# A change to a kernel

A Trainium2 kernel in Tile for eight cores. Each change is traced through the code before it is run; then its result is given, and at the end why.

## The inputs

From the reference program:

~~~python
kernel_name = 'mk_vit_tower_d1_tok_img512_r4_4118a8'
~~~

The reference program's inputs, by name, type and shape, before any split over the cores:

~~~text
x: bfloat16 [64, 3, 176, 208]
L0_tok_W: bfloat16 [128, 768]
L0_tok_b: bfloat16 [128]
L0_tok_cls_token: bfloat16 [1, 1, 128]
L0_tok_pos_emb: bfloat16 [1, 144, 1]
L0_attn_Wq: bfloat16 [128, 128]
L0_attn_Wk: bfloat16 [128, 128]
L0_attn_Wv: bfloat16 [128, 128]
L0_attn_Wb: bfloat16 [8, 128]
L0_attn_mixing: bfloat16 [8, 128]
L0_attn_Wd: bfloat16 [128, 128]
L0_attn_bd: bfloat16 [128]
L0_ffn_gate_w: bfloat16 [16, 128]
L0_ffn_expert_bias: bfloat16 [16]
L0_ffn_shared_gate_up: bfloat16 [256, 128]
L0_ffn_shared_down: bfloat16 [128, 128]
L0_ffn_expert_gate_up: bfloat16 [16, 256, 128]
L0_ffn_expert_down: bfloat16 [16, 128, 128]
~~~

## The kernel

This version passes the check below.

~~~python
import contextlib
import concourse.bass as bass
import concourse.tile as tile
from concourse import mybir
from concourse.libnrt import PhysicalAddress, get_dma_mask_from_physical
from concourse.replica_groups import logical_to_physical_core_id
BF = mybir.dt.bfloat16
HF = mybir.dt.float16
F32 = mybir.dt.float32
AF = mybir.ActivationFunctionType
ALU = mybir.AluOpType
NB = 8
L = 144
NT = NB * L
D = 128
NE = 16
SHIFT = 48.0
ZLO, ZHI = 1e-25, 1e30
WLO, WHI = 3.4e-4, 2980.0
def input_shard_spec():
    return {"x": (("core_a", "core_b", "hbm"), None, None, None)}
def kernel(tc, ins, outs):
    nc = tc.nc
    ins = {k: v[:] for k, v in ins.items()}
    out = outs[0][:]
    x = ins["x"]
    PE, ACT, DVE, POOL = nc.tensor, nc.scalar, nc.vector, nc.gpsimd
    def toks(ap, c, j):
        return ap[:, 384 * c:384 * c + 384].rearrange("p (a j) -> p j a", j=3)[:, j]
    with tc.sbuf_pool(name="const", bufs=1) as cp, \
         tc.sbuf_pool(name="big", bufs=1) as big, \
         tc.sbuf_pool(name="work", bufs=2) as wk, \
         tc.tile_pool(name="dram", bufs=1, space=bass.MemoryType.DRAM) as dr, \
         contextlib.ExitStack() as late:
        embs = contextlib.ExitStack()
        emb = embs.enter_context(tc.sbuf_pool(name="emb", bufs=1))
        ACT.preload_act_table_set("natural_log_exp_and_others")
        ident = cp.tile([128, 128], BF, name="ident")
        DVE.memset(ident[:], 0.0)
        POOL.affine_select(out=ident[:], in_=ident[:], pattern=[[-1, 128]], compare_op=ALU.not_equal,
                           fill=1.0, base=0, channel_multiplier=1)
        krem = big.tile([128, NB, 32], HF, name="krem")
        vw = big.tile([128, NB, 8, 32], HF, name="vw")
        vwr = big.tile([128, NB, 8, 32], HF, name="vwr")
        wz = big.tile([128, NB, 8, 8], HF, name="wz")
        wzr = big.tile([128, NB, 8, 8], HF, name="wzr")
        DVE.memset(krem[:].rearrange("p b s -> p (b s)").bitcast(mybir.dt.uint32), 0)
        for t in (vw, vwr, wz, wzr):
            DVE.memset(t[:].rearrange("p b h s -> p (b h s)").bitcast(mybir.dt.uint32), 0)
        Wt = emb.tile([128, 784], BF, name="Wt")
        nc.sync.dma_start(out=Wt[:, 0:768], in_=ins["L0_tok_W"])
        wqkv = cp.tile([128, 3, 128], BF, name="wqkv")
        vec = cp.tile([4, 128], BF, name="vec")
        X = emb.tile([128, 2, 11, 416], BF, name="X")
        def xload(blk, seq):
            for i in range(12):
                j, c = i // 3, i % 3
                seq[i % len(seq)].dma_start(
                    out=X[32 * j + 8 * c:32 * j + 8 * c + 8, blk],
                    in_=x[blk * 4 + j, c].rearrange("(pw p1h p1l) w -> p1h pw (p1l w)", p1h=8, p1l=2))
        xload(0, [ACT, nc.sync, POOL])
        for r, n in enumerate((ins["L0_tok_b"].unsqueeze(0), ins["L0_tok_cls_token"][0],
                               ins["L0_attn_bd"].unsqueeze(0), ins["L0_attn_bd"].unsqueeze(0))):
            ACT.dma_start(out=vec[r:r + 1], in_=n)
        xload(1, [nc.sync, POOL])
        wd = cp.tile([128, 128], BF, name="wd")
        wsm = cp.tile([32, 128], BF, name="wsm")
        pos = cp.tile([1, L], BF, name="pos")
        ebias = cp.tile([128, NE], BF, name="ebias")
        for i, n in enumerate(("L0_attn_Wq", "L0_attn_Wk", "L0_attn_Wv")):
            nc.sync.dma_start(out=wqkv[:, i], in_=ins[n])
        nc.sync.dma_start(out=wsm[0:8], in_=ins["L0_attn_Wb"])
        nc.sync.dma_start(out=wsm[8:16], in_=ins["L0_attn_mixing"])
        nc.sync.dma_start(out=wsm[16:32], in_=ins["L0_ffn_gate_w"])
        nc.sync.dma_start(out=wd[:], in_=ins["L0_attn_Wd"])
        nc.sync.dma_start(out=pos[:], in_=ins["L0_tok_pos_emb"][0].rearrange("n o -> o n"))
        nc.sync.dma_start(out=ebias[:], in_=ins["L0_ffn_expert_bias"].unsqueeze(0).to_broadcast([128, NE]))
        WguT = big.tile([128, NE + 1, 256], BF, name="WguT")
        WdnT = big.tile([128, NE + 1, 128], BF, name="WdnT")
        egu = ins["L0_ffn_expert_gate_up"].rearrange("e f d -> (e f) d")
        edn = ins["L0_ffn_expert_down"].rearrange("e d f -> (e d) f")
        nc.sync.dma_start_transpose(out=WguT[:, NE], in_=ins["L0_ffn_shared_gate_up"])
        nc.sync.dma_start_transpose(out=WdnT[:, NE], in_=ins["L0_ffn_shared_down"])
        for i in range(4):
            nc.sync.dma_start_transpose(out=WguT[:, 4 * i:4 * i + 4].rearrange("p a b -> p (a b)"), in_=egu[1024 * i:1024 * i + 1024])
            nc.sync.dma_start_transpose(out=WdnT[:, 4 * i:4 * i + 4].rearrange("p a b -> p (a b)"), in_=edn[512 * i:512 * i + 512])
        IC = cp.tile([128, 2, 128], BF, name="IC")
        POOL.tensor_copy(out=IC[:, 0], in_=ident[:])
        POOL.tensor_scalar(out=IC[:, 1], in0=ident[:], scalar1=-1.0 / 128, scalar2=None, op0=ALU.add)
        ones = cp.tile([128, 128], BF, name="ones")
        POOL.memset(ones[:], 1.0 / 128)
        one1 = cp.tile([1, L], BF, name="one1")
        POOL.memset(one1[:], 1.0)
        cst = cp.tile([128, 2], F32, name="cst")
        POOL.memset(cst[:, 0:1], 1e-5)
        POOL.memset(cst[:, 1:2], -SHIFT)
        zini = cp.tile([1, 4, 32], BF, name="zini")
        POOL.memset(zini[:], 1.0)
        POOL.memset(zini[:, :, 0:8], 0.0)
        Sel = cp.tile([128, 4, 2, 4, 32], BF, name="Sel")
        bm = cp.tile([128, 4], F32, name="bm")
        hT = big.tile([128, NB, L], HF, name="hT")
        hTf = hT[:].rearrange("p b l -> p (b l)")
        xn = big.tile([128, 4, 304], HF, name="xn")
        POOL.memset(xn[:, :, 288:304], 0.0)
        qmA = big.tile([128, 4, 8, 288], HF, name="qmA")
        kT = big.tile([128, NB, L], HF, name="kT")
        ctxn = big.tile([128, 2, NT], HF, name="ctxn")
        x2 = big.tile([128, NT], HF, name="x2")
        gts = {}
        wexa = big.tile([128, 80], F32, name="wexa")
        zrs = big.tile([128, 2, L], F32, name="zrs")
        zh = big.tile([128, 2, 2, L], BF, name="zh")
        okz = big.tile([128, 2, L], BF, name="okz")
        okw = big.tile([128, 80], BF, name="okw")
        one1c = cp.tile([128, 1], BF, name="one1c")
        POOL.memset(one1c[:], 1.0)
        flag = cp.tile([1, 2], mybir.dt.int32, name="flag")
        gTs = big.tile([NE, 3, 128, 3], HF, name="gTs")
        gdr = dr.tile([3, NE, 384], HF, name="gdr")
        psS = contextlib.ExitStack()
        psA = contextlib.ExitStack()
        ps = psA.enter_context(tc.psum_pool(name="ps", bufs=1, side="left"))
        pss = psS.enter_context(tc.psum_pool(name="pss", bufs=1, side="right"))
        live = {}
        def mm(shape, dt=F32, pad=0):
            t = mm_(shape, dt)
            for _ in range(pad):
                PE.matmul(t[:].rearrange("p a b -> p (a b)") if len(shape) == 3 else t[:], lhsT=ident[:],
                          rhs=mixrep[:, 0], start=True, stop=True)
            return t
        def mm_(shape, dt=F32):
            if "psL" in live:
                return fbank("u", shape, dt)
            return ps.tile(shape, dt, name="mm", tag="mm", bufs=4)
        def sp():
            return pss.tile([128, 2, 512], F32, name="S", tag="S", bufs=2)
        warm = ps.tile([128, 128], F32, name="warm", tag="mm", bufs=4)
        for _ in range(26):
            PE.matmul(warm[:], lhsT=ident[:], rhs=ident[:], start=True, stop=True)
        Wp = emb.tile([128, 32, 128], BF, name="Wp")
        Wr = emb.tile([128, 32, 4, 32], BF, name="Wr")
        DVE.memset(Wr[:, :, :, 24:32].rearrange("p s j k -> p (s j) k"), 0.0)
        wsrc = Wt[:, 0:768].rearrange("d (p1h p1l p2 c) -> d (p1l p2) c p1h", p1h=8, p1l=2, p2=16)
        for half in range(2):
            hs = slice(16 * half, 16 * half + 16)
            for j in range(4):
                DVE.tensor_copy(out=Wr[:, hs, j, 0:24].rearrange("d s (c p) -> d s c p", c=3), in_=wsrc[:, hs])
        for q in range(4):
            pw_ = mm([128, 8, 128], BF)
            for j in range(8):
                PE.transpose(pw_[:, j], Wr[:, q * 8 + j].rearrange("p r k -> p (r k)"), ident[:])
            DVE.tensor_copy(out=Wp[:, q * 8:q * 8 + 8], in_=pw_[:])
        vcol = cp.tile([128, 4], F32, name="vcol")
        def vcols():
            pv_ = mm([128, 4], BF)
            PE.transpose(pv_[:, 0:4], vec[:], ident[0:4, 0:4])
            DVE.tensor_copy(out=vcol[:], in_=pv_[:])
            DVE.tensor_copy(out=hT[:, :, 0], in_=vcol[:, 1:2].to_broadcast([128, NB]))
        def embed(blk):
            if blk == 1:
                st = [mm([128, 143])[:] for _ in range(4)]
            else:
                sa, sb = sp(), sp()
                st = [sa[:, 0, 0:143], sa[:, 1, 0:143], sb[:, 0, 0:143], sb[:, 1, 0:143]]
            for s in range(32):
                p1l, p2 = s // 16, s % 16
                for j in range(4):
                    rhs = X[32 * j:32 * j + 24, blk].rearrange("p pw (l ph q) -> p l q pw ph", l=2, q=16)[:, p1l, p2]
                    PE.matmul(st[j], lhsT=Wp[32 * j:32 * j + 24, s], rhs=rhs,
                              start=(s == 0), stop=(s == 31), tile_position=(32 * j, 0))
            if blk == 0:
                vcols()
            for j in range(4):
                dst = hT[:, 4 * blk + j, 1:L]
                if j % 2:
                    DVE.tensor_scalar(out=dst, in0=st[j], scalar1=vcol[:, 0:1], scalar2=None, op0=ALU.add)
                else:
                    ACT.activation(out=dst, in_=st[j], func=AF.Identity, bias=vcol[:, 0:1])
        POOL.tensor_copy(out=Sel[:].rearrange("p j g h i -> p j (g h) i"),
                        in_=ident[:].rearrange("p (j r) -> p j r", j=4)[:, :, 0:8].unsqueeze(3).to_broadcast([128, 4, 8, 32]))
        wqT = cp.tile([128, 3, 128], BF, name="wqT")
        wsT = cp.tile([128, 32], F32, name="wsT")
        wsTb = cp.tile([128, 32], BF, name="wsTb")
        wvb = cp.tile([128, 136], BF, name="wvb")
        mixrep = cp.tile([128, 8, 288], BF, name="mixrep")
        wdp = cp.tile([128, 8, 32], BF, name="wdp")
        POOL.memset(wdp[:], 0.0)
        wdT = cp.tile([128, 2, 2, 128], HF, name="wdT")
        def weights():
            pq_ = mm([128, 4, 128], BF)
            for i in range(3):
                PE.transpose(pq_[:, i], wqkv[:, i], ident[:])
            PE.transpose(pq_[:, 3, 0:32], wsm[:], ident[0:32, 0:32])
            DVE.tensor_copy(out=wqT[:], in_=pq_[:, 0:3])
            DVE.tensor_copy(out=wvb[:, 0:128], in_=pq_[:, 2])
            DVE.tensor_copy(out=wvb[:, 128:136], in_=pq_[:, 3, 0:8])
            DVE.tensor_copy(out=wsT[:], in_=pq_[:, 3, 0:32])
            DVE.tensor_copy(out=wsTb[:], in_=pq_[:, 3, 0:32])
            for h in range(0, 8, 4):
                DVE.tensor_copy(out=mixrep[:, h:h + 4], in_=wsTb[:, 8 + h:12 + h].unsqueeze(2).to_broadcast([128, 4, 288]))
            DVE.tensor_reduce(out=bm[:], in_=ident[:].rearrange("p (j r) -> p j r", j=4)[:, :, 0:16], axis=mybir.AxisListType.X, op=ALU.add)
        def wd_prep():
            POOL.tensor_copy(out=wdp[:, :, 0:16], in_=wd[:].rearrange("p (h i) -> p h i", i=16))
            POOL.tensor_copy(out=wdp[:, 0, 16:17], in_=vcol[:, 2:3])
            pd_ = mm([128, 2, 256])
            for g in range(2):
                PE.matmul(pd_[:, g], lhsT=wdp[:, 4 * g:4 * g + 4].rearrange("p a b -> p (a b)"),
                          rhs=IC[:].rearrange("p a b -> p (a b)"), start=True, stop=True)
            DVE.tensor_copy(out=wdT[:].rearrange("p g c d -> p (g c d)"), in_=pd_[:].rearrange("p g c -> p (g c)"))
        qms, Es, Ers = {}, {}, {}
        def ln1(key, lhs_rhs, pad=0):
            hc = mm([128, 288], pad=pad)
            for n, (a, b) in enumerate(lhs_rhs):
                PE.matmul(hc[:], lhsT=a, rhs=b, start=(n == 0), stop=(n == len(lhs_rhs) - 1))
            sq = wk.tile([128, 288], BF, name="sq", bufs=3)
            ACT.activation(out=sq[:], in_=hc[:], func=AF.Square)
            if key[0] == "j" and key[1] > 1:
                hs = wk.tile([128, 288], HF, name="hs", bufs=3)
                DVE.tensor_copy(out=hs[:], in_=hc[:])
                hc = hs
            live[key] = [hc, sq]
        def ln2(key, pad=0):
            var = mm([128, 288], pad=pad)
            PE.matmul(var[:], lhsT=ones[:], rhs=live[key][1][:], start=True, stop=True)
            rs = wk.tile([128, 288], F32, name="rs")
            ACT.activation(out=rs[:], in_=var[:], func=AF.Ln, bias=cst[:, 0:1])
            live[key].append(rs)
        def ln3(key, dst):
            hc, _, rs = live.pop(key)
            ACT.activation(out=rs[:], in_=rs[:], func=AF.Exp, scale=-0.5)
            DVE.tensor_tensor(out=dst, in0=hc[:], in1=rs[:], op=ALU.mult)
        def xq(q):
            return xn[:, q, 0:288]
        def A1(q):
            ln1(("a", q), [(IC[:, 1], hTf[:, q * 288:q * 288 + 288])])
        def A2(q):
            ln2(("a", q))
        def A3(q):
            ln3(("a", q), xq(q))
        def A4(q):
            pq = mm([128, 288])
            PE.matmul(pq[:], lhsT=wqT[:, 0], rhs=xq(q), start=True, stop=True)
            pk = mm([128, 288])
            PE.matmul(pk[:], lhsT=wqT[:, 1], rhs=xq(q), start=True, stop=True)
            qs = wk.tile([128, 288], HF, name="qs")
            DVE.tensor_copy(out=qs[:], in_=pq[:])
            DVE.tensor_copy(out=kT[:, 2 * q:2 * q + 2].rearrange("p b l -> p (b l)"), in_=pk[:])
            live["k", q] = pk
            qms[q] = qmA[:, q]
            live["q", q] = qs
        def K(q):
            pk = live.pop(("k", q))
            ACT.copy(out=krem[:, 2 * q:2 * q + 2, 0:16], in_=pk[:].rearrange("p (b l) -> p b l", b=2)[:, :, 128:144])
        def A5(q, h):
            DVE.tensor_tensor(out=qms[q][:, h:h + 4], in0=live["q", q][:].unsqueeze(1).to_broadcast([128, 4, 288]),
                              in1=mixrep[:, h:h + 4], op=ALU.mult)
        def A6(q):
            pvt = mm([128, 2, 136])
            for b in range(2):
                PE.matmul(pvt[:, b], lhsT=xq(q)[:, b * L:b * L + 128], rhs=wvb[:], start=True, stop=True)
            wex = wexa[:, 16 * q:16 * q + 16].rearrange("p (b h) -> p b h", b=2)
            ACT.activation(out=wex, in_=pvt[:, :, 128:136], func=AF.Exp, scale=0.25)
            ACT.copy(out=vw[:, 2 * q:2 * q + 2, :, 16], in_=wex)
            ACT.copy(out=wz[:, 2 * q:2 * q + 2].rearrange("p b h s -> p b (h s)")[:, :, 0:64:9], in_=wex)
            for b in range(2):
                DVE.tensor_tensor(out=vw[:, 2 * q + b, :, 0:16], in0=pvt[:, b, 0:128].rearrange("p (h i) -> p h i", i=16),
                                  in1=wex[:, b].unsqueeze(2).to_broadcast([128, 8, 16]), op=ALU.mult)
        def v_rem(pk_):
            pvr = mm([128, 136])
            for j in range(4):
                t = (j % 2) * L + 128
                PE.matmul(pvr[32 * j:32 * j + 32], lhsT=xn[:, 2 * pk_ + j // 2, t:t + 32], rhs=wvb[:], start=True, stop=True)
            wexr = wexa[:, 64 + 8 * pk_:72 + 8 * pk_]
            ACT.activation(out=wexr, in_=pvr[:, 128:136], func=AF.Exp, scale=0.25)
            wexm = wk.tile([128, 4, 8], F32, name="wexm")
            DVE.tensor_tensor(out=wexm[:], in0=wexr.unsqueeze(1).to_broadcast([128, 4, 8]),
                              in1=bm[:].unsqueeze(2).to_broadcast([128, 4, 8]), op=ALU.mult)
            bs = slice(pk_ * 4, pk_ * 4 + 4)
            for h0 in range(0, 8, 4):
                DVE.tensor_tensor(out=vwr[:, bs, h0:h0 + 4, 0:16],
                                  in0=pvr[:, 16 * h0:16 * h0 + 64].rearrange("p (h i) -> p h i", i=16).unsqueeze(1).to_broadcast([128, 4, 4, 16]),
                                  in1=wexm[:, :, h0:h0 + 4].unsqueeze(3).to_broadcast([128, 4, 4, 16]), op=ALU.mult)
            ACT.copy(out=vwr[:, bs, :, 16], in_=wexm[:])
            ACT.copy(out=wzr[:, bs].rearrange("p b h s -> p b (h s)")[:, :, 0:64:9], in_=wexm[:])
        def expS(dst, S):
            ACT.activation(out=dst.rearrange("p (a h) l -> p a (h l)", a=2), in_=S[:, :, 0:288],
                           func=AF.Exp, scale=0.25, bias=cst[:, 1:2])
        def S(b, hg):
            if hg == 0:
                Es[b] = wk.tile([128, 8, L], BF, name="E", tag="E", bufs=8)
            st = sp()
            for hh in range(2):
                h = hg * 4 + hh * 2
                PE.matmul(st[:, hh, 0:288], lhsT=kT[:, b, 0:128],
                          rhs=qms[b // 2][:, h:h + 2, (b % 2) * L:(b % 2) * L + L], start=True, stop=True)
            expS(Es[b][:, hg * 4:hg * 4 + 4], st)
        def SR(pk_, hg):
            if hg == 0:
                Ers[pk_] = wk.tile([128, 8, L], BF, name="Er", tag="Er", bufs=2)
            st = sp()
            for hh in range(2):
                h = hg * 4 + hh * 2
                for j in range(4):
                    b = pk_ * 4 + j
                    PE.matmul(st[32 * j:32 * j + 32, hh, 0:288], lhsT=krem[:, b],
                              rhs=qms[b // 2][:, h:h + 2, (b % 2) * L:(b % 2) * L + L], start=True, stop=True)
            expS(Ers[pk_][:, hg * 4:hg * 4 + 4], st)
        cx = {}
        def P(b):
            o = ps.tile([128, 2, L], F32, name="o", tag="mm", bufs=4)
            for g in range(2):
                for n, (src, vv) in enumerate(((Es[b], vw), (Ers[b // 4], vwr))):
                    for hh in range(4):
                        h = 4 * g + hh
                        PE.matmul(o[32 * hh:32 * hh + 32, g], lhsT=vv[:, b, h], rhs=src[:, h],
                                  start=(g == 0 and n == 0), stop=(n == 1), tile_position=(0, 32 * hh),
                                  skip_group_check=True)
            cx[b] = wk.tile([128, 2, L], F32, name="cx", tag="cx", bufs=4)
            DVE.tensor_copy(out=cx[b][:], in_=o[:])
        def in_range(ok, src, lo, hi):
            t = wk.tile([128, L], BF, name="above")
            w = src.shape[-1]
            POOL.tensor_scalar(out=t[:, 0:w], in0=src, scalar1=lo, scalar2=None, op0=ALU.is_gt)
            POOL.tensor_scalar(out=ok, in0=src, scalar1=hi, scalar2=None, op0=ALU.is_lt)
            POOL.tensor_tensor(out=ok, in0=ok, in1=t[:, 0:w], op=ALU.mult)
        def F1(pk_):
            if pk_ == 0:
                in_range(okw[:], wexa[:], WLO, WHI)
            in_range(okz[:, pk_], zrs[:, pk_], 1.001 / ZHI, 0.999 / ZLO)
        def Z1(b0, b1):
            zc = mm([128, L])
            pk_ = b0 // 4
            rows = slice(32 * (b0 % 4), 32 * ((b1 - 1) % 4) + 32)
            PE.matmul(zc[:], lhsT=zini[:].rearrange("o a b -> o (a b)"), rhs=one1[:], start=True, stop=False, skip_group_check=True)
            for n in range(2):
                for h in range(8):
                    for b in range(b0, b1):
                        j = 32 * (b % 4)
                        PE.matmul(zc[j:j + 8], lhsT=(wz if n == 0 else wzr)[:, b, h],
                                  rhs=(Es[b] if n == 0 else Ers[pk_])[:, h], start=False, stop=(n == 1 and h == 7),
                                  tile_position=(0, j), skip_group_check=True)
            zr = zrs[rows, pk_]
            DVE.tensor_scalar(out=zr, in0=zc[rows], scalar1=ZLO, scalar2=ZHI, op0=ALU.max, op1=ALU.min)
            DVE.reciprocal(out=zr, in_=zr)
        def Z2(b0, b1):
            pk_ = b0 // 4
            rows = slice(32 * (b0 % 4), 32 * ((b1 - 1) % 4) + 32)
            DVE.tensor_copy(out=zh[rows, pk_, 0], in_=zrs[rows, pk_])
            DVE.tensor_tensor(out=zh[rows, pk_, 1], in0=zrs[rows, pk_], in1=zh[rows, pk_, 0], op=ALU.subtract)
        def Z3(b, pad=0):
            j, o = b % 4, 64 * (b // 2 % 2)
            zrep = mm([128, 2, L], pad=pad)
            for g in range(2):
                for n in range(2):
                    PE.matmul(zrep[:, g], lhsT=Sel[o:o + 64, j, g].rearrange("p h i -> p (h i)"), rhs=zh[o:o + 64, b // 4, n],
                              start=(n == 0), stop=(n == 1), tile_position=(o, 0))
            DVE.tensor_tensor(out=ctxn[:, :, b * L:b * L + L], in0=cx[b][:], in1=zrep[:], op=ALU.mult)
        def F2(pk_):
            bad = wk.tile([1, 2], F32, name="bad")
            ct = mm([1, 2, L])
            PE.matmul(ct[:, 0], lhsT=one1c[:], rhs=okz[:, pk_], start=True, stop=True)
            PE.matmul(ct[:, 1, 0:80], lhsT=one1c[:], rhs=okw[:], start=True, stop=True)
            DVE.tensor_reduce(out=bad[:, 0:1], in_=ct[:, 0], axis=mybir.AxisListType.X, op=ALU.add)
            DVE.tensor_reduce(out=bad[:, 1:2], in_=ct[:, 1, 0:80], axis=mybir.AxisListType.X, op=ALU.add)
            DVE.tensor_tensor(out=bad[:, 0:1], in0=bad[:, 0:1], in1=bad[:, 1:2], op=ALU.add)
            DVE.tensor_scalar(out=flag[:, pk_:pk_ + 1], in0=bad[:, 0:1], scalar1=128.0 * (L + 80), scalar2=None, op0=ALU.is_lt)
        def robust(rb, pk_):
            wbr = rb.tile([128, 8, 72], BF, name="wbr")
            DVE.tensor_copy(out=wbr[:], in_=wsTb[:, 0:8].unsqueeze(2).to_broadcast([128, 8, 72]))
            vf = rb.tile([128, 2, 8, 32], HF, name="vf")
            DVE.memset(vf[:], 0.0)
            DVE.memset(vf[:, :, :, 16:17], 1.0)
            with tc.For_i(2 * pk_, 2 * pk_ + 2) as q:
                with tc.For_i(0, 2 * L, L) as t0:
                    def cols(n, l):
                        return xn[:, bass.ds(q, 1), bass.ds(t0 + l, n)].rearrange("p o n -> p (o n)")
                    xb = cols(L, 0)
                    pv = mm([128, 2, 128])
                    PE.matmul(pv[:, 0], lhsT=cols(128, 0), rhs=wvb[:, 0:128], start=True, stop=True)
                    PE.matmul(pv[0:16, 1], lhsT=cols(16, 128), rhs=wvb[:, 0:128], start=True, stop=True)
                    DVE.tensor_copy(out=vf[:, 0, :, 0:16], in_=pv[:, 0].rearrange("p (h i) -> p h i", i=16))
                    DVE.tensor_copy(out=vf[0:16, 1, :, 0:16], in_=pv[0:16, 1].rearrange("p (h i) -> p h i", i=16))
                    with tc.For_i(0, L, 72) as l0:
                        pT = rb.tile([128, 8, 72], BF, name="pT")
                        pR = rb.tile([16, 8, 72], BF, name="pR")
                        for h0 in range(0, 8, 2):
                            sc = mm([72, 2, L])
                            for i in range(2):
                                PE.matmul(sc[:, i], lhsT=qmA[:, bass.ds(q, 1), h0 + i, bass.ds(t0 + l0, 72)].rearrange("p o n -> p (o n)"),
                                          rhs=kT[:].rearrange("p (q b) l -> p q (b l)", b=2)[:, bass.ds(q, 1), bass.ds(t0, L)].rearrange("p o n -> p (o n)"),
                                          start=True, stop=False)
                                PE.matmul(sc[:, i], lhsT=wbr[:, h0 + i], rhs=xb, start=False, stop=True)
                            mx = rb.tile([72, 2], F32, name="mx")
                            DVE.tensor_reduce(out=mx[:], in_=sc[:], axis=mybir.AxisListType.X, op=ALU.max)
                            DVE.tensor_scalar(out=mx[:], in0=mx[:], scalar1=-0.25, scalar2=None, op0=ALU.mult)
                            pr = rb.tile([72, 2, L], F32, name="pr")
                            zz = rb.tile([72, 2], F32, name="zz")
                            for i in range(2):
                                ACT.activation(out=pr[:, i], in_=sc[:, i], func=AF.Exp, scale=0.25, bias=mx[:, i:i + 1])
                            DVE.tensor_reduce(out=zz[:], in_=pr[:], axis=mybir.AxisListType.X, op=ALU.add)
                            DVE.reciprocal(out=zz[:], in_=zz[:])
                            pn = rb.tile([72, 2, L], BF, name="pn")
                            DVE.tensor_tensor(out=pn[:], in0=pr[:], in1=zz[:].unsqueeze(2).to_broadcast([72, 2, L]), op=ALU.mult)
                            tp = mm([128, 2, 2, 72], BF)
                            for i in range(2):
                                PE.transpose(tp[:, 0, i], pn[:, i, 0:128], ident[0:72, 0:72])
                                PE.transpose(tp[0:16, 1, i], pn[:, i, 128:144], ident[0:72, 0:72])
                            DVE.tensor_copy(out=pT[:, h0:h0 + 2], in_=tp[:, 0])
                            DVE.tensor_copy(out=pR[:, h0:h0 + 2], in_=tp[0:16, 1])
                        o = mm([128, 2, 72])
                        for g in range(2):
                            for n in range(2):
                                for hh in range(4):
                                    h = 4 * g + hh
                                    PE.matmul(o[32 * hh:32 * hh + 32, g], lhsT=vf[:, 0, h] if n == 0 else vf[0:16, 1, h],
                                              rhs=pT[:, h] if n == 0 else pR[:, h], start=(g == 0 and n == 0), stop=(n == 1),
                                              tile_position=(0, 32 * hh), skip_group_check=True)
                        DVE.tensor_copy(out=ctxn[:].rearrange("p g (q t) -> p g q t", q=4)[:, :, bass.ds(q, 1), bass.ds(t0 + l0, 72)].rearrange("p g o t -> p g (o t)"), in_=o[:])
                pair = lambda t: t.rearrange("p (q t) -> p q t", q=4)[:, bass.ds(q, 1)].rearrange("p o t -> p (o t)")
                ln1("r", [(IC[:, 1], pair(hTf))] + [(wdT[:, g, 1], pair(ctxn[:, g])) for g in range(2)])
                ln2("r")
                ln3("r", pair(x2[:]))
        def J1(q, pad=0):
            t0 = q * 288
            ln1(("j", q), [(IC[:, 1], hTf[:, t0:t0 + 288])] + [(wdT[:, g, 1], ctxn[:, g, t0:t0 + 288]) for g in range(2)], pad)
        def J2(q, pad=0):
            ln2(("j", q), pad)
        def J3(q):
            ln3(("j", q), x2[:, q * 288:q * 288 + 288])
        def G1(cs):
            n = 3 * len(cs)
            lg = mm([128, n, NE])
            for i in range(n):
                PE.matmul(lg[:, i], lhsT=toks(x2[:], cs[0] + i // 3, i % 3), rhs=wsTb[:, 16:32], start=True, stop=True)
            aff = wk.tile([128, n, NE], F32, name="aff%d" % n, bufs=1)
            ACT.activation(out=aff[:], in_=lg[:], func=AF.Exp, scale=-1.0)
            ACT.activation(out=aff[:], in_=aff[:], func=AF.Ln, bias=1.0)
            ACT.activation(out=aff[:], in_=aff[:], func=AF.Exp, scale=-1.0)
            live["g", cs[0]] = aff
        def G2(cs):
            n = 3 * len(cs)
            aff = live["g", cs[0]]
            sc = wk.tile([128, n, NE], F32, name="sc%d" % n, bufs=1)
            DVE.tensor_tensor(out=sc[:], in0=aff[:], in1=ebias[:].unsqueeze(1).to_broadcast([128, n, NE]), op=ALU.add)
            m8 = wk.tile([128, n, 8], F32, name="m8%d" % n, bufs=1)
            for i in range(n):
                DVE.max(out=m8[:, i], in_=sc[:, i])
            DVE.tensor_tensor(out=sc[:], in0=sc[:], in1=m8[:, :, 2:3].to_broadcast([128, n, NE]), op=ALU.is_ge)
            DVE.tensor_tensor(out=sc[:], in0=sc[:], in1=aff[:], op=ALU.mult)
            live["sc", cs[0]] = sc
        def G3(cs):
            n = 3 * len(cs)
            sc = live["sc", cs[0]]
            sm = wk.tile([128, n], F32, name="sm%d" % n, bufs=1)
            DVE.tensor_reduce(out=sm[:], in_=sc[:], axis=mybir.AxisListType.X, op=ALU.add)
            DVE.tensor_scalar(out=sm[:], in0=sm[:], scalar1=1e-9, scalar2=None, op0=ALU.add)
            DVE.reciprocal(out=sm[:], in_=sm[:])
            gt = wk.tile([128, n, NE], BF, name="gt%d" % n, bufs=1)
            DVE.tensor_tensor(out=gt[:], in0=sc[:], in1=sm[:].unsqueeze(2).to_broadcast([128, n, NE]), op=ALU.mult)
            live["gt", cs[0]] = gt
        def G4(cs):
            gt = live["gt", cs[0]]
            for i, c in enumerate(cs):
                gtp = mm([NE, 3, 128], BF)
                for j in range(3):
                    PE.transpose(gtp[:, j], gt[:, 3 * i + j], ident[:])
                DVE.tensor_copy(out=gTs[:, c], in_=gtp[:].rearrange("e j p -> e p j"))
        def G5(cs):
            for i, c in enumerate(cs):
                nc.sync.dma_start(out=gdr[c], in_=gTs[:, c].rearrange("e p j -> e (p j)"))
                gf = gdr[c].rearrange("e t -> (e t)").unsqueeze(0)
                for i in range(4):
                    nc.sync.dma_start(out=wbc[:, c, 4 * i:4 * i + 4].rearrange("p e t -> p (e t)"),
                                      in_=gf[:, 4 * i * 384:(4 * i + 4) * 384].to_broadcast([128, 4 * 384]))
        posr = cp.tile([1, NB, L], BF, name="posr")
        POOL.tensor_copy(out=posr[:], in_=pos[:].unsqueeze(1).to_broadcast([1, NB, L]))
        posf = posr[:].rearrange("p b l -> p (b l)")
        res = big.tile([128, 3, 384], BF, name="res")
        ofl = out.rearrange("b n d -> (b n) d")
        def residual(c, acc):
            for j in range(3):
                mms = [(toks(hTf, c, j), IC[:, 0]), (toks(ctxn[:, 0], c, j), wdT[:, 0, 0]), (toks(ctxn[:, 1], c, j), wdT[:, 1, 0]),
                       (toks(posf, c, j), one1[:, 0:128])]
                for n, (a, b) in enumerate(mms):
                    PE.matmul(acc[:, j], lhsT=a, rhs=b, start=(j == 0 and n == 0), stop=False, skip_group_check=True)
        def W(n):
            t = live["psR"].tile([128, 384], F32, name="g", tag="g", bufs=1)
            for _ in range(n):
                PE.matmul(t[:, 0:288], lhsT=ident[:], rhs=mixrep[:, 0], start=True, stop=True)
        nxt = {"g": 0, "u": 0}
        def fbank(tag, shape, dt=F32):
            ring = [live["psR"]] if tag == "g" else [live["psL"]] * 3
            if tag == "g" and "psL" in live:
                ring.append(live["psL"])
            k = nxt[tag] % len(ring)
            nxt[tag] += 1
            p = ring[k]
            return p.tile(shape, dt, name=tag, tag=tag, bufs=ring.count(p))
        accs = {}
        def R(c):
            if c not in accs:
                accs[c] = live["psR"].tile([128, 3, 128], F32, name="acc", tag="acc", bufs=3)
            residual(c, accs[c])
        def gate_up(c, e, xw):
            g = fbank("g", [128, 384])
            PE.matmul(g[:], lhsT=WguT[:, e, 0:128], rhs=x2[:, 384 * c:384 * c + 384], start=True, stop=True)
            u = fbank("u", [128, 384])
            PE.matmul(u[:], lhsT=WguT[:, e, 128:256], rhs=xw, start=True, stop=True)
            return g, u
        def act_mul(g, u, nm="hd", bufs=5):
            sg = wk.tile([128, 384], HF, name="sg", bufs=4)
            ACT.activation(out=sg[:], in_=g[:], func=AF.Silu)
            hd = wk.tile([128, 384], HF, name=nm, bufs=bufs)
            DVE.tensor_tensor(out=hd[:], in0=u[:], in1=sg[:], op=ALU.mult)
            return hd
        def down(acc, hd, e, last):
            for j in range(3):
                PE.matmul(acc[:, j], lhsT=hd[:].rearrange("p (a j) -> p j a", j=3)[:, j],
                          rhs=WdnT[:, e], start=False, stop=last, skip_group_check=True)
        def weigh(c, e, eng):
            xw = wk.tile([128, 384], HF, name="xw", bufs=7)
            eng.tensor_tensor(out=xw[:], in0=x2[:, 384 * c:384 * c + 384], in1=wbc[:, c, e], op=ALU.mult)
            return xw
        sends = []
        def stream():
            units = [(c, e) for c in range(3) for e in range(NE)]
            on_dve = lambda i: i < 3 or i % 10 in (3, 6, 9)
            AHEAD, LAG = 5, 2
            xws, pend = {}, []
            def take(i):
                if i < len(units):
                    xws[i] = weigh(*units[i], DVE if on_dve(i) else POOL)
            def put():
                c, e, hd = pend.pop(0)
                last = e == NE - 1
                down(accs[c], hd, e, last)
                if last:
                    ACT.copy(out=res[:, c], in_=accs[c][:].rearrange("p j d -> p (j d)"))
                    sends.append(c)
            gus = [gate_up(c, NE, x2[:, 384 * c:384 * c + 384]) for c in range(2)]
            R(1)
            hds0 = []
            for c in range(3):
                hds0.append(act_mul(*gus[c], "hds", 3))
                if c == 0:
                    gus.append(gate_up(2, NE, x2[:, 768:1152]))
                if c == 2:
                    R(2)
                yield
            for k in range(AHEAD):
                take(k)
            for i, (c, e) in enumerate(units):
                take(i + AHEAD)
                if e == 0:
                    down(accs[c], hds0[c], NE, False)
                pend.append((c, e, act_mul(*gate_up(c, e, xws.pop(i)[:]))))
                if len(pend) > LAG:
                    put()
                yield
            while pend:
                put()
            yield
        MAN = {mybir.EngineType.PE, mybir.EngineType.Activation, mybir.EngineType.DVE}
        with tc.manual_schedule(engines=MAN):
            embed(0)
            embed(1)
            embs.close()
            lt = late.enter_context(tc.sbuf_pool(name="lt", bufs=1))
            wbc = lt.tile([128, 3, NE, 384], HF, name="wbc")
            every = lt.tile([128, 8, 3, 384], BF, name="every")
            A1(0)
            weights()
            A2(0)
            A1(1)
            A3(0)
            A2(1)
            A4(0)
            A5(0, 0)
            A3(1)
            A5(0, 4)
            S(0, 0)
            A4(1)
            A1(2)
            S(0, 1)
            K(0)
            A6(0)
            A2(2)
            S(1, 0)
            A5(1, 0)
            A3(2)
            S(1, 1)
            A5(1, 4)
            K(1)
            A6(1)
            A1(3)
            S(2, 0)
            A4(2)
            A2(3)
            S(2, 1)
            A5(2, 0)
            A3(3)
            S(3, 0)
            A5(2, 4)
            K(2)
            A6(2)
            S(3, 1)
            A4(3)
            def repair(pk_):
                assert pk_ in (0, 1)
                fv = nc.values_load(flag[0:1, pk_:pk_ + 1], min_val=0, max_val=1, skip_runtime_bounds_check_because="a comparison's result")
                with tc.If(fv != 0, preferred_fallthrough_block=True, name="robust"):
                    with tc.sbuf_pool(name="rb", bufs=2) as rb:
                        robust(rb, pk_)
                        if pk_ == 0:
                            for st in (G1, G2, G3, G4):
                                st([0])
                            R(0)
            fs = stream()
            def U(n):
                for _ in range(n):
                    next(fs)
            v_rem(0)
            SR(0, 0)
            A5(3, 0)
            SR(0, 1)
            A5(3, 4)
            K(3)
            A6(3)
            P(0)
            S(4, 0)
            P(1)
            S(4, 1)
            P(2)
            v_rem(1)
            S(5, 0)
            P(3)
            SR(1, 0)
            Z1(0, 4)
            S(5, 1)
            wd_prep()
            SR(1, 1)
            Z2(0, 4)
            F1(0)
            S(6, 0)
            Z3(0, 2)
            Z3(1)
            P(4)
            S(6, 1)
            Z3(2)
            Z3(3)
            J1(0, 1)
            P(5)
            S(7, 0)
            J2(0)
            J1(1, 1)
            S(7, 1)
            P(6)
            F2(0)
            J3(0)
            J2(1)
            J3(1)
            Z1(4, 8)
            P(7)
            F1(1)
            psS.close()
            live["psR"] = late.enter_context(tc.psum_pool(name="psR", bufs=1, side="right", reuse_waits="tile"))
            G1([0])
            R(0)
            Z2(4, 8)
            Z3(4)
            G2([0])
            Z3(5)
            Z3(6)
            Z3(7)
            J1(2, 1)
            G3([0])
            J1(3, 1)
            J2(2)
            G4([0])
            repair(0)
            G5([0])
            J2(3)
            F2(1)
            J3(2)
            J3(3)
            repair(1)
            psA.close()
            live["psL"] = late.enter_context(tc.psum_pool(name="psL", bufs=1, side="left", reuse_waits="tile"))
            G1([1, 2])
            G2([1, 2])
            U(1)
            G3([1, 2])
            U(1)
            G4([1, 2])
            G5([1, 2])
            U(3)
            with tc.collective(replica_groups=[list(range(8))], shared_outs=[every[:]], sems=3) as cc:
                def peer(arm, r):
                    phys = logical_to_physical_core_id(arm.logical - arm.logical % 8 + r, arm.node_id_4)
                    return phys, PhysicalAddress.from_phys(phys, node_id=arm.node_id_4)
                def send(c):
                    for arm in tc.SwitchCoreId([mybir.EngineType.Pool, mybir.EngineType.SP]):
                        me = arm.logical % 8
                        mine = int(arm) % 128
                        p0, pa0 = peer(arm, 0)
                        if me:
                            cc.remote_dma(every[:, me, c], res[:, c], remote_sem=cc.sems[c], pid=pa0.pnc, routing_id=pa0.rid,
                                          dma_engine_mask=get_dma_mask_from_physical(mine, p0))
                        else:
                            if c == 0:
                                cc.wait_entry_barrier(synchronizes=[every[:]])
                            inc = sum(bin(get_dma_mask_from_physical(peer(arm, r)[0], p0)).count("1") for r in range(1, 8))
                            cc.wait_inc(cc.sems[c], inc, acquire=[every[:]])
                            for r in range(8):
                                src = res[:, c] if r == 0 else every[:, r, c]
                                nc.sync.dma_start(out=ofl[r * NT + 384 * c:r * NT + 384 * c + 384].rearrange("(p j) d -> p (j d)", j=3), in_=src)
                lag = 0
                for _ in fs:
                    lag = lag + 1 if sends else 0
                    if lag > 3:
                        send(sends.pop(0))
                        lag = 0
                while sends:
                    send(sends.pop(0))
        late.close()
~~~

## The check

Each version is built for the chip and then run in the instruction-level simulator with its race detector on. The run must end, and the outputs must be finite and agree with the reference within bounds. A version can fail by a data race, a semaphore race, a deadlock, NaN or inf, wrong values, a read of memory that it has not written, or a refusal by the build. The simulator fills memory that was never written with NaN and refuses most reads of bytes that still belong to an earlier tile. Tile gives a tile its slot at its first write; tiles of one tag take their slots in the order in which the code first writes them, while other ready work may be reordered; a deadlock over slots is found when the kernel is built.

## Change 1, to the kernel above

~~~diff
--- before.py
+++ after.py
@@ -14,8 +14,8 @@
 NT = NB * L
 D = 128
 NE = 16
-SHIFT = 48.0
-ZLO, ZHI = 1e-25, 1e30
+SHIFT = 70.0
+ZLO, ZHI = 1e-33, 1e32
 WLO, WHI = 3.4e-4, 2980.0
 def input_shard_spec():
     return {"x": (("core_a", "core_b", "hbm"), None, None, None)}
~~~

### Trace

1. The diff has one hunk, two lines. `SHIFT` goes from 48.0 to 70.0; it reaches `POOL.memset(cst[:, 1:2], -SHIFT)`, the bias column of `expS`. `ZLO, ZHI` go from 1e-25, 1e30 to 1e-33, 1e32; they reach the clamp in `Z1` and the two bounds in `F1`. No tag, shape, bank, semaphore or index changes.

2. Does any operand become illegal? `cst` is F32, so -70 is exact. The clamp immediates 1e-33 and 1e32 are normal fp32 values (normals run from about 1.18e-38 to 3.4e38). `1.001 / ZHI` is 1.001e-32 and `0.999 / ZLO` is 9.99e32, both normal. The Trainium skill's VectorE page says immediates are fp32 with fp32 internal compute, so `Z1` can hold its constants. The F1 comparisons on POOL write 0 or 1 into BF as before. Nothing here is refused.

3. Does E survive the smaller scale? `expS` computes exp(0.25·S − 70) into a bf16 tile. For a score s = 0.25·S of 0 it is exp(-70) = 4.0e-31, and bf16 has the fp32 exponent range. The smallest normal, 1.18e-38, is exp(-87.3), so terms are lost only for s below about -17.3. Before, that was -39.3. For a row of 144 scores near 0 with weights near 1, Z is about 5.7e-29; a lost term at s = -18 is smaller by exp(-18) against one typical term. That loss is far below bf16 error.

4. Does the clamp cut a normal row? Taking logs, ln(1e-33) = -75.99 and ln(1e32) = 73.68. With the shift added back, log-sum-exp must lie between -5.99 and 143.7. Before, the window was -57.56 + 48 = -9.56 to 69.08 + 48 = 117.1. The lower end rises by 3.6, the upper by 26.6. A row of 144 scores near 0 has log-sum-exp near 4.97, about eleven above the new floor.

5. What of a row below the floor? `DVE.tensor_scalar(out=zr, ... op0=ALU.max, op1=ALU.min)` makes Z = 1e-33, whose reciprocal is 1e33, above 9.99e32, so `okz` is 0. At the top Z = 1e32 gives 1e-32, below 1.001e-32, also 0. `F2` counts below 128·(L+80) and sets `flag`, so `repair(pk_)` recomputes with row maxima. The guard bounds follow the clamp because both use the same names. The rows filled by `zini` with 1.0 have reciprocal 1, inside the window.

6. Does the split reciprocal lose bits? For Z = 5.7e-29, zr is about 1.8e28; `zh` part 0 is bf16 of that and part 1 is the difference, at most about 2^-8 of it, below about 7e25. Both are normal. At the other extreme, zr near 1e-32 leaves a remainder near 2e-35, still normal. `Sel` is 0 or 1, so `zrep` is their fp32 sum.

7. Does `cx * zrep` over- or underflow? `o` sums E·vw: 4e-31 times values of order one, 144 terms, fp32 in PSUM, copied to the F32 tile `cx`. Times 1.8e28 the product is an ordinary weighted mean, which fits the fp16 `ctxn`. Near the floor, cx of order 1e-33 times 1e33 stays order one.

8. Remainder keys: `krem` columns 16 to 31 are zero, so their E is exp(-70), finite, and `vwr`/`wzr` carry zero there through `bm`. No NaN arises. E overflows only past s = 158, above the former 136, so inf is further away.

9. A corner remains: a row just above the floor whose flushed keys hold weights near 2980 could lose 144 · 1.18e-38 · 2980 = 5e-33, more than 1e-33, unseen by the guard. With weights near 1 on the other keys it needs nearly all scores below about -11, together with extreme weights on the flushed keys. The input distribution is not printed; layer-normalised input makes this unlikely but does not exclude it.

10. Ordering, slots and waits are as in the version given. The riskiest access is the read of Z by the clamp with its raised floor; the line that closes it is `in_range(okz[:, pk_], zrs[:, pk_], 1.001 / ZHI, 0.999 / ZLO)`, which routes out-of-window rows to `robust`. A pass is expected, with wrong values from lost small terms the only visible alternative.

Verdict before the run: it passes the check (chance of passing: 90 in 100).

### Result

The version passed the check.

## Why change 1 passed

A near version produced NaN or inf:

~~~text
concourse.bass_interp.WorkerFailure: Worker process crashed during simulation: 1 (exit code 1), 2 (exit code 1), 3 (exit code 1), 4 (exit code 1), 5 (exit code 1), 6 (exit code 1), 7 (exit code 1), 8 (exit code 1)
Worker 1 raised bass_rust.NonfiniteError: dt.float32@S_636_set:[[1024, 128], [512, 2], [1, 288]]_acted has 2245 nonfinite elements, 3.0449761284722223%
(The other workers' errors are in this exception's `raised`, and on stderr.)
~~~

From that version to this one:

~~~diff
--- before.py
+++ after.py
@@ -15,6 +15,6 @@
 D = 128
 NE = 16
-SHIFT = -60.0
-ZLO, ZHI = 1e-25, 1e30
+SHIFT = 70.0
+ZLO, ZHI = 1e-33, 1e32
 WLO, WHI = 3.4e-4, 2980.0
 def input_shard_spec():
~~~

`expS` is the place most exposed: exp(0.25·S + bias), with `bias=cst[:, 1:2]` set by `POOL.memset(cst[:, 1:2], -SHIFT)`. No row maximum is subtracted there, so a finite E rests on the shift alone. By fp32 arithmetic the largest exponent is about 88.7.

The near version's `SHIFT = -60.0` makes the bias +60, so any 0.25·S above about 28.7 overflows. Its message names an activation result over a [128, 2, 288] view of an `S` tile, the shape `expS` reads, with 2245 of 73728 elements nonfinite, 3.045 %. Such scores therefore occur. `repair` could not help: the simulator stops at E, before `F2` sets the flag.

With `SHIFT = 70.0` overflow needs a score above about 158.7, against 136.7 in the starting version. The cost is at the low end, where E leaves the normal range below about -17.3. The lowered `ZLO` follows the shift, so a row must have log-sum-exp above about -5.99. Rows clamped at either end fail `in_range(okz[:, pk_], zrs[:, pk_], 1.001 / ZHI, 0.999 / ZLO)` and go to `robust`, which uses row maxima. These limits come from the code and number formats. How many rows took that path is not printed.

On a chip. No chip run of this version is shown, and a pass in the simulator leaves that open.

The trace in hindsight. The forecast was right. Step 8 decided it with "E overflows only past s = 158, above the former 136" (88.7 + 70 and 88.7 + 48); step 5 closed the clamp. Steps 3, 4, 6 and 7 worked with scores near 0 as an example. The near run shows scores above 28.7 in 3.045 % of one tile, so that example does not describe every row. Step 9 rested on a guess about the inputs. Its bound, 144 · 1.18e-38 · 2980 = 5.1e-33 against a floor of 1e-33, recounts correctly. The pass settles that corner for the tested inputs only; other inputs are not run.

To carry over. When a constant softmax shift changes, check its sign and the score at which exp overflows before any guard can act, then recompute the clamp and guard window relative to the new shift.
